# A change to a kernel

A Trainium2 kernel in Tile for eight cores. Each change is traced through the code before it is run; then its result is given, and at the end why.

## The inputs

From the reference program:

~~~python
kernel_name = 'mk_decoder_postln_d1_seqx_r4_0e3bf9'
~~~

The reference program's inputs, by name, type and shape, before any split over the cores:

~~~text
x: bfloat16 [8, 112, 512]
ctx_512: bfloat16 [8, 375, 128]
L0_attn_wq_down: bfloat16 [384, 512]
L0_attn_wq_up: bfloat16 [2048, 384]
L0_attn_wq_rope: bfloat16 [1024, 384]
L0_attn_q_norm_w: bfloat16 [384]
L0_attn_wkv_down: bfloat16 [128, 512]
L0_attn_kv_norm_w: bfloat16 [128]
L0_attn_wkv_up: bfloat16 [4096, 128]
L0_attn_wk_rope: bfloat16 [64, 512]
L0_attn_wo: bfloat16 [512, 2048]
L0_xattn_Wq: bfloat16 [512, 512]
L0_xattn_Wkv_expand: bfloat16 [1024, 128]
L0_xattn_Wout: bfloat16 [512, 512]
L0_ffn_gate_w: bfloat16 [512, 16]
L0_ffn_gate_b: bfloat16 [16]
L0_ffn_ew1: bfloat16 [16, 512, 128]
L0_ffn_eb1: bfloat16 [16, 128]
L0_ffn_ew2: bfloat16 [16, 128, 512]
L0_ffn_eb2: bfloat16 [16, 512]
L0_ffn_sw1: bfloat16 [2, 512, 2048]
L0_ffn_sb1: bfloat16 [2, 2048]
L0_ffn_sw2: bfloat16 [2, 2048, 512]
L0_ffn_sb2: bfloat16 [2, 512]
~~~

## The kernel

This version passes the check below. Parts that the changes do not touch are left out, as marked.

~~~python
import contextlib
import math
import ml_dtypes
import numpy as np
import concourse.bass as bass
import concourse.tile as tile
from concourse import mybir
from concourse.libnrt import PhysicalAddress, get_dma_mask_from_physical, logical_to_physical_core_id
BF = mybir.dt.bfloat16
F16 = mybir.dt.float16
F32 = mybir.dt.float32
ACT = mybir.ActivationFunctionType
ALU = mybir.AluOpType
AX = mybir.AxisListType
POOL = mybir.EngineType.Pool
T = 112
D = 512
# ... lines 18 to 20 left out
ARMS = 512
# ... lines 22 to 51 left out
        for two in range(2):
# ... lines 53 to 59 left out
def _peers(arm):
    base = arm.logical - arm.logical % 8
    out = []
    for r in range(8):
        pa = PhysicalAddress.from_phys(logical_to_physical_core_id(base + r, arm.node_id_4, trn_type="TRN2"))
        out.append((pa, get_dma_mask_from_physical(arm.pa.phys, pa.phys)))
    return out
def kernel(tc, ins, outs):
    nc = tc.nc
    out = outs[0]
    I = {k.replace("L0_", ""): v for k, v in ins.items()}
    V, S, P, G = nc.vector, nc.scalar, nc.tensor, nc.gpsimd
# ... lines 72 to 74 left out
    with contextlib.ExitStack() as st:
        pool = st.enter_context(tc.tile_pool(name="sb", bufs=1))
        wk = st.enter_context(tc.tile_pool(name="wk", bufs=2))
        pmm = st.enter_context(tc.tile_pool(name="pmm", bufs=4, space=bass.MemoryType.PSUM))
        ptp = st.enter_context(tc.tile_pool(name="ptp", bufs=2, space=bass.MemoryType.PSUM))
        pac = st.enter_context(tc.tile_pool(name="pac", bufs=1, space=bass.MemoryType.PSUM))
        def sb(shape, name, dt=BF):
            return pool.tile(shape, dt, name=name)
        def mm_t():
            return pmm.tile([128, 512], F32, name="mmp", tag="mm")
        def tp_t(dt=BF):
            return ptp.tile([128, 512 if dt == F32 else 1024], dt, name="tpp", tag="tp")
        def tm_t():
            return pmm.tile([128, 1024], BF, name="mmb", tag="mm")
        def acc_t(tag):
            return pac.tile([128, 512], F32, name="acc" + tag, tag="acc" + tag)
        S.preload_act_table_set("natural_log_exp_and_others")
        every = [sb([T, 4, D], f"every{h}") for h in range(2)]
        st.enter_context(tc.manual_schedule(engines=MANUAL))
# ... lines 94 to 96 left out
        wqd = sb([128, 3, 512], "wqd")
        wkd = sb([128, 2, 512], "wkd")
        nwb = sb([T, 512], "nwb")
        ctx = sb([T, 128], "ctx")
        gw = sb([128, 4, 16], "gw")
        gb = sb([T, 16], "gb")
        bia = sb([24, 128], "bia")
        b2 = sb([18, 512], "b2")
        sw1 = [sb([128, 4, 1024], f"sw1_{q}") for q in range(2)]
        sw2 = [sb([128, 8, 512], f"sw2_{q}") for q in range(2)]
        ew1 = sb([128, 8, 512], "ew1")
        ew2 = sb([128, 8, 512], "ew2")
        wkvu = sb([128, 8, 128], "wkvu")
        wqr = sb([128, 2, 384], "wqr")
        wos = sb([128, 4, 512], "wos")
        xwq = sb([128, 4, 128], "xwq")
        xwo = sb([128, 4, 128], "xwo")
        xwkv = sb([128, 2, 128], "xwkv")
        mineC = sb([128, 1280], "mineC", F16)
        scr = sb([1, 2], "scr", F16)
        wqu = sw2[1][:].rearrange("p a b -> p (a b)")[:, 0:1536].rearrange("p (k c) -> p k c", k=4)
        def load_ffn():
            nc.sync.dma_start(scr[:], agC[0:1, 0, 0:2])
            for q in range(2):
                src = I["ffn_sw1"][0, :, q * 1024 : (q + 1) * 1024].rearrange("(p k) h -> p k h", k=4)
                nc.sync.dma_start(sw1[q][:], src)
            for q in range(2):
                src = I["ffn_sw2"][0, q * 1024 : (q + 1) * 1024, :].rearrange("(j p) d -> p j d", p=128)
                nc.sync.dma_start(sw2[q][:], src)
            nc.sync.dma_start(ew1[:], I["ffn_ew1"].rearrange("e (p k) h -> p e (k h)", k=4))
            nc.sync.dma_start(ew2[:], I["ffn_ew2"].rearrange("e p d -> p e d"))
        wrv = I["attn_wk_rope"].rearrange("(i two) c -> two i c", two=2)
# ... lines 129 to 160 stand in the diff
        sinT = rope[:, T : 2 * T]
        cosN = rope[0:T, 2 * T : 2 * T + 32]
        sinN = rope[0:T, 2 * T + 32 : 2 * T + 96]
        warm = wk.tile([128, 512], BF, name="warm", bufs=1)
        V.memset(warm[:], 0.0)
        tp = tp_t(F32)
# ... lines 167 to 173 stand in the diff
            return t
        eps6 = const("eps6", 1e-6)
        eps5 = const("eps5", 1e-5)
        euler = const("euler", math.e)
        lsc = const("lsc", -0.5 * math.log(192.0))
# ... lines 179 to 184 left out
        id16 = sb([128, 128], "id16", F16)
        V.tensor_copy(id16[:], ident)
        a1 = [sb([128, 2, 3, 192], f"a1_{i}", F16) for i in range(4)]
        a2 = [sb([128, 2048], f"a2_{i}", F16) for i in range(4)]
        bo = [sb([128, 2048], f"bo_{i}", F16) for i in range(4)]
        agC = sb([128, 4, 1280], "agC", F16)
        x3 = sb([T, D], "x3")
# ... lines 192 to 194 left out
        a1f = [t[:].rearrange("p c ch f -> p (c ch f)") for t in a1]
# ... lines 196 to 199 left out
        def out_w(s):
            return bo[s][:]
        with tc.collective(
            replica_groups=[list(range(8))],
            shared_outs=[t[:] for t in (*a1[1:], *a2[1:], *bo[1:], agC, x2m, cx, ypm, *every)],
            sems=18,
        ) as cc:
            def piece(arm, src, dst, flip, k):
                pa = _peers(arm)[arm.logical % 8 ^ flip][0]
                return ([src], [bass.Dst(dst, rid=pa.rid, pnc=pa.pnc, write_sem=cc.sems[k].sem)])
            def send(*pieces):
# ... lines 211 to 238 stand in the diff
            for k in range(4):
                P.transpose(tp[:, k * T : (k + 1) * T], xs[:, k * 128 : (k + 1) * 128], ident[0:T, 0:T])
            xT = sb([128, 4, T], "xT")
            V.tensor_copy(xT[:].rearrange("p k t -> p (k t)"), tp[:, 0 : 4 * T])
# ... lines 243 to 256 stand in the diff
                P.matmul(ps2[0:T, 0:64], xT[:, k, :], wdT[:, k, 512:576], start=(k == 0), stop=(k == 3))
            tpr = tm_t()
            for i in range(6):
                P.transpose(tpr[:, i * 128 : (i + 1) * 128], wqr[:, i // 3, (i % 3) * 128 : (i % 3 + 1) * 128], ident)
            tv = tpr[:, 0:768].rearrange("p (i f) -> p i f", i=6)
            av = a1[0][:].rearrange("p c ch f -> p (c ch) f")
            junk = sb([T, 512], "junk")
            ss = sb([T, 2], "ss", F32)
            S.activation(junk[:, 0:384], ps[0:T, 0:384], ACT.Square, scale=1.0 / math.sqrt(384.0), accum_out=ss[:, 0:1])
            S.activation(junk[:, 384:512], ps[0:T, 384:512], ACT.Square, scale=1.0 / math.sqrt(128.0), accum_out=ss[:, 1:2])
            V.tensor_copy(av[:, :, 0:128], tv)
            V.tensor_copy(av[:, :, 128:192], tv[:, :, 0:64])
            lg = sb([T, 2], "lg", F32)
            S.activation(lg[:], ss[:], ACT.Ln, bias=eps6[0:T, :])
# ... lines 271 to 282 stand in the diff
            V.scalar_tensor_tensor(kvn[:], ps[0:T, 384:512], rst[:, 1:2], nwb[:, 384:512], ALU.mult, ALU.mult)
# ... lines 284 to 297 stand in the diff
                V.tensor_sub(krr[:, 2 + h, :, h, :], k1[:], krr[:, h, :, h, :])
            maskb = mask.unsqueeze(1).broadcast_to([T, 4, T])
            qaT = sb([128, 16, T], "qaT", F16)
            qhi = sb([128, 8, T], "qhi", F16)
            qlo = sb([128, 8, T], "qlo", F16)
            vv = sb([T, 16, 128], "vv", F16)
            y = acc_t("0")
            tiles = {}
            def f2(ap):
                return ap.rearrange("p a b -> p (a b)")
            def vproj(g):
                ps = mm_t()
                P.matmul(ps[0:T, :], kvcT[:], abs_w(g)[:, 1536:2048], start=True, stop=True)
                (S.copy if g % 2 else V.tensor_copy)(f2(vv[:, 4 * g : 4 * g + 4, :]), ps[0:T, :])
            def q_rope_mm(g):
                ps = mm_t()
                for sw in range(2):
                    for c in range(2):
                        for ch in range(3):
                            P.matmul(
                                ps[:, (2 * sw + c) * T : (2 * sw + c + 1) * T],
                                rope_w(g)[:, c, ch, 64 * sw : 64 * sw + 128],
                                qcT[:, ch, :],
                                start=(ch == 0),
                                stop=(ch == 2),
                            )
                tiles["qr", g] = ps
            def q_rope(g):
                ps = tiles["qr", g]
                t1 = wk.tile([128, 2, T], F32, name="t1")
                t2 = wk.tile([128, 2, T], F32, name="t2")
                V.tensor_mul(t1[:], ps[:, 0 : 2 * T].rearrange("p (c t) -> p c t", c=2), cosT.unsqueeze(1).broadcast_to([128, 2, T]))
                V.tensor_mul(
                    t2[:], ps[:, 2 * T : 4 * T].rearrange("p (c t) -> p c t", c=2), sinT.unsqueeze(1).broadcast_to([128, 2, T])
                )
                V.tensor_add(f2(t1[:]), f2(t1[:]), f2(t2[:]))
                S.copy(f2(qhi[:, 2 * g : 2 * g + 2, :]), f2(t1[:]))
                tiles["t1", g] = t1
            def q_low(g):
                V.tensor_sub(f2(qlo[:, 2 * g : 2 * g + 2, :]), f2(tiles["t1", g][:]), f2(qhi[:, 2 * g : 2 * g + 2, :]))
            def q_abs(g):
                ps = mm_t()
                for j in range(4):
                    for ch in range(3):
                        P.matmul(
                            ps[:, j * T : (j + 1) * T],
                            abs_w(g)[:, ch * 512 + j * 128 : ch * 512 + (j + 1) * 128],
                            qcT[:, ch, :],
                            start=(ch == 0),
                            stop=(ch == 2),
                        )
                S.copy(f2(qaT[:, 4 * g : 4 * g + 4, :]), ps[:, 0 : 4 * T])
            def scores(g):
                ps = mm_t()
                P.matmul(ps[0:T, 0 : 4 * T], ident[0:T, 0:T], maskb, start=True, stop=False)
                for v in range(2):
                    for c in range(2):
                        o = ps[0:T, 2 * c * T : 2 * (c + 1) * T]
                        P.matmul(o, qhi[:, 2 * g + c, :], kpad[:, 2 * v : 2 * v + 2, :], start=False, stop=False)
                for j in range(4):
                    P.matmul(ps[0:T, j * T : (j + 1) * T], qaT[:, 4 * g + j, :], kvcT[:], start=False, stop=False)
                for c in range(2):
# ... lines 360 to 415 stand in the diff
                    for j in range(4):
                        P.transpose(
                            tp[:, hh * 512 + j * 128 : hh * 512 + (j + 1) * 128],
                            wos[:, j, (2 * hf + hh) * 128 : (2 * hf + hh + 1) * 128],
                            ident,
# ... lines 421 to 465 stand in the diff
                for c in range(4):
                    P.matmul(
                        ps[:, c * T : (c + 1) * T],
                        agC[:, c // 2, 1024 + (c % 2) * 128 : 1152 + (c % 2) * 128],
                        ctxT[:],
# ... lines 471 to 532 stand in the diff
            x1T = sb([128, 4, T], "x1T", F16)
            V.tensor_copy(f2(x1T[:]), tp[:, 0 : 4 * T])
            V.tensor_sub(hl1[:, 1, :], x32[:], hl1[:, 0, :])
            qpT = sb([128, 4, T], "qpT", F16)
            busy(idle, 1)
            ps = acc_t("1")
            for c in range(4):
                for k in range(4):
                    P.matmul(
                        ps[:, c * T : (c + 1) * T],
                        agC[:, c, k * 128 : (k + 1) * 128],
                        x1T[:, k, :],
# ... lines 545 to 551 stand in the diff
            for c in range(4):
# ... lines 553 to 566 stand in the diff
                    sh[:],
                    sx[j][0:T, 0 : 4 * T].rearrange("p (j k) -> p j k", j=4),
                    nmx[j][:].unsqueeze(2).broadcast_to([T, 4, T]),
                )
                return sh
            def x_exp(j, sh):
                p = wk.tile([T, 4, T], F16, name=f"px{j}", bufs=1)
                if sh is not None:
                    S.activation(f2(p[:]), f2(sh[:]), ACT.Exp)
# ... lines 576 to 582 stand in the diff
                    P.transpose(tp[0:T, c * T : (c + 1) * T], px[j][:, c, :], id16[0:T, 0:T])
                pT = wk.tile([T, 4, T], F16, name=f"pTx{j}", bufs=1)
                copy(f2(pT[:]), tp[0:T, 0 : 4 * T])
                pTx[j] = pT
            def x_pv(j):
                for c in range(4):
                    h = 4 * c + j
                    P.matmul(po[c // 2][:, h % 8, :], pTx[j][:, c, :], v33[:, h, :], start=True, stop=True)
# ... lines 591 to 624 stand in the diff
                    P.transpose(
                        tp[:, i * T : (i + 1) * T], xon[:, 4 * c : 4 * c + 4, :].rearrange("p h d -> p (h d)"), id16[0:T, 0:T]
                    )
                tps.append(tp)
# ... lines 629 to 637 stand in the diff
            def x2_transposes(e):
                tp = tp_t(F16)
# ... lines 640 to 646 stand in the diff
                send(piece(arm, f2(x2T[:, 0:4, :]), f2(x2m[:]), 1, 12))
            cc.wait_inc(cc.sems[12], 16, acquire=[x2m[:]])
            units = [(0, 0), (0, 4), (0, 8)] + [(1, c) for c in range(0, 24, 4)] + [(0, 12), (0, 16), (0, 20)]
            ys = {}
            hps = {}
            hTs = {}
            def w1(u):
                who, first = units[u]
# ... lines 655 to 662 left out
            def gelu(u):
                who, first = units[u]
                hT = wk.tile([128, 4, T], BF, name="hT", bufs=4)
                for j in range(4):
                    n = first + j
                    S.activation(hT[:, j, :], hps[u][:, j * T : (j + 1) * T], ACT.Gelu, bias=b1[:, n : n + 1])
                if first >= 16:
                    hg = wk.tile([128, 4, T], BF, name="hG", bufs=4)
# ... lines 671 to 688 stand in the diff
            w1(1)
            ps = tp_t(F32)
            for k in range(8):
                P.matmul(ps[0:T, 0:16], x2T[:, k, :], gw[:, k % 4, :], start=(k == 0), stop=(k == 7))
            gelu(0)
            gl = sb([T, 16], "gl", F32)
            V.tensor_add(gl[:], ps[0:T, 0:16], gb[:])
# ... lines 696 to 698 left out
            V.tensor_scalar(ga[:], gl[:], top[:, 0:1], None, ALU.subtract)
            ge = sb([T, 16], "ge", F32)
            G.tensor_tensor(ge[:], euler[0:T, :].broadcast_to([T, 16]), ga[:], ALU.pow)
# ... lines 702 to 709 stand in the diff
            V.tensor_reduce(gs[:], ge[:], AX.X, ALU.add)
            gr = sb([T, 1], "gr", F32)
            V.reciprocal(gr[:], gs[:])
            gm = sb([T, 16], "gm", F32)
            V.tensor_scalar(gm[:], gl[:], top[:, 1:2], gr[:], ALU.is_ge, ALU.mult)
# ... lines 715 to 731 left out
            def combine():
# ... lines 733 to 736 left out
                for arm in tc.SwitchCoreId([POOL], n=ARMS):
                    h = arm.logical % 2
                    send(
                        piece(arm, cT[8 * (1 - h) : 8 * (1 - h) + 8, :], cx[:, 1, :], 1, 13),
                        piece(arm, cT[8 * h : 8 * h + 8, :], cx[:, 0, :], 0, 13),
                    )
# ... lines 743 to 749 stand in the diff
                    bcast(2 * u - 13)
                w1(u)
                gelu(u - 1)
                w2(u - 2)
                if u == 10:
                    half = sb([T, D], "half", F16)
                    V.tensor_copy(half[:], ys[1][0:T, :])
                    for arm in tc.SwitchCoreId([POOL], n=ARMS):
                        send(piece(arm, half[:], ypm[:], 1, 14))
                    cc.wait_inc(cc.sems[14], 16, acquire=[ypm[:]])
            gelu(11)
# ... lines 761 to 769 stand in the diff
                cc.remote_dma_fused(
                    [
                        bass.RemoteDMATransfer(
                            dma_engine_mask=m,
                            srcs=[x3[:]],
                            dsts=[bass.Dst(every[me // 4][:, me % 4, :], rid=pa.rid, pnc=pa.pnc, write_sem=cc.sems[16 + me // 4].sem)],
# ... lines 776 to 779 left out
                if me == 0:
                    for half, inc in ((0, 64), (1, 32)):
                        cc.wait_inc(cc.sems[16 + half], inc, acquire=[every[half][:]])
                        nc.sync.dma_start(out[4 * half : 4 * half + 4].rearrange("r t d -> t r d"), every[half][:])
~~~

## The check

Each version is built for the chip and then run in the instruction-level simulator with its race detector on. The run must end, and the outputs must be finite and agree with the reference within bounds. A version can fail by a data race, a semaphore race, a deadlock, NaN or inf, wrong values, a read of memory that it has not written, or a refusal by the build. The simulator fills memory that was never written with NaN and refuses most reads of bytes that still belong to an earlier tile. Tile gives a tile its slot at its first write; tiles of one tag take their slots in the order in which the code first writes them, while other ready work may be reordered; a deadlock over slots is found when the kernel is built.

## Change 1, to the kernel above

~~~diff
--- before.py
+++ after.py
@@ -129,32 +129,32 @@
         wqv = I["attn_wq_rope"].rearrange("(h hi two) c -> two hi h c", h=2, two=2)
         nc.sync.dma_start(con[:, 0:128], cdram[:, 0:128])
         nc.scalar.dma_start(xs[:], I["x"][0, :, :])
-        nc.sync.dma_start(wkd[:, 0, :], I["attn_wkv_down"][:, :])
-        nc.scalar.dma_start(wkd[0:32, 1, :], wrv[0])
-        nc.sync.dma_start(wqd[:, 0, :], I["attn_wq_down"][0:128, :])
+        nc.sync.dma_start(wqd[:], I["attn_wq_down"].rearrange("(j p) d -> p j d", p=128))
+        nc.scalar.dma_start(wkd[:, 0, :], I["attn_wkv_down"][:, :])
+        nc.sync.dma_start(wkd[0:32, 1, :], wrv[0])
         nc.scalar.dma_start(wkd[32:64, 1, :], wrv[1])
-        for j in range(1, 3):
-            nc.sync.dma_start(wqd[:, j, :], I["attn_wq_down"][128 * j : 128 * j + 128, :])
         for e in range(2):
             nc.sync.dma_start(wqr[64 * e : 64 * e + 64], wqv[e])
+        nc.sync.dma_start(wkvu[:], I["attn_wkv_up"].rearrange("(h p) c -> p h c", p=128))
+        nc.sync.dma_start(nwb[:, 0:384], I["attn_q_norm_w"].rearrange("(o e) -> o e", o=1).broadcast_to([T, 384]))
+        nc.sync.dma_start(nwb[:, 384:512], I["attn_kv_norm_w"].rearrange("(o e) -> o e", o=1).broadcast_to([T, 128]))
         nc.sync.dma_start(rope[0:T, 2 * T :], rdram[0:T, 2 * T :])
         nc.sync.dma_start(wqu, I["attn_wq_up"].rearrange("(h p) c -> p h c", p=128))
-        nc.sync.dma_start(nwb[:, 0:384], I["attn_q_norm_w"].rearrange("(o e) -> o e", o=1).broadcast_to([T, 384]))
-        nc.sync.dma_start(nwb[:, 384:512], I["attn_kv_norm_w"].rearrange("(o e) -> o e", o=1).broadcast_to([T, 128]))
-        nc.sync.dma_start(wkvu[:], I["attn_wkv_up"].rearrange("(h p) c -> p h c", p=128))
         nc.sync.dma_start(rope[:, 0 : 2 * T], rdram[:, 0 : 2 * T])
         nc.sync.dma_start(con[0:T, 128:240], cdram[0:T, 128:240])
-        nc.sync.dma_start(wos[:], I["attn_wo"].rearrange("(j p) c -> p j c", p=128))
-        nc.sync.dma_start(xwq[:], I["xattn_Wq"].rearrange("p (k c) -> p k c", k=4))
-        nc.sync.dma_start(xwkv[:], I["xattn_Wkv_expand"].rearrange("(k p) c -> p k c", p=128))
-        nc.sync.dma_start(xwo[:], I["xattn_Wout"].rearrange("(k p) c -> p k c", p=128))
-        nc.sync.dma_start(ctx[:], I["ctx_512"][0, 0:T, :])
-        nc.sync.dma_start(bia[0:16, :], I["ffn_sb1"].rearrange("s (j p) -> (s j) p", p=128))
-        nc.sync.dma_start(bia[16:24, :], I["ffn_eb1"][:, :])
-        nc.sync.dma_start(gw[:], I["ffn_gate_w"].rearrange("(p k) e -> p k e", k=4))
-        nc.sync.dma_start(gb[:], I["ffn_gate_b"].rearrange("(o e) -> o e", o=1).broadcast_to([T, 16]))
-        nc.sync.dma_start(b2[0:16, :], I["ffn_eb2"][:, :])
-        nc.sync.dma_start(b2[16:18, :], I["ffn_sb2"][:, :])
+        def load_wo():
+            nc.sync.dma_start(wos[:], I["attn_wo"].rearrange("(j p) c -> p j c", p=128))
+        def load_small():
+            nc.sync.dma_start(xwq[:], I["xattn_Wq"].rearrange("p (k c) -> p k c", k=4))
+            nc.sync.dma_start(xwkv[:], I["xattn_Wkv_expand"].rearrange("(k p) c -> p k c", p=128))
+            nc.sync.dma_start(xwo[:], I["xattn_Wout"].rearrange("(k p) c -> p k c", p=128))
+            nc.sync.dma_start(ctx[:], I["ctx_512"][0, 0:T, :])
+            nc.sync.dma_start(bia[0:16, :], I["ffn_sb1"].rearrange("s (j p) -> (s j) p", p=128))
+            nc.sync.dma_start(bia[16:24, :], I["ffn_eb1"][:, :])
+            nc.sync.dma_start(gw[:], I["ffn_gate_w"].rearrange("(p k) e -> p k e", k=4))
+            nc.sync.dma_start(gb[:], I["ffn_gate_b"].rearrange("(o e) -> o e", o=1).broadcast_to([T, 16]))
+            nc.sync.dma_start(b2[0:16, :], I["ffn_eb2"][:, :])
+            nc.sync.dma_start(b2[16:18, :], I["ffn_sb2"][:, :])
         ident = con[:, 0:128]
         mask = con[0:T, 128:240]
         cosT = rope[:, 0:T]
@@ -167,7 +167,7 @@
         def busy(out, n):
             for _ in range(n):
                 P.matmul(out[:, 0:512], warm[:, 0:128], warm[:], start=True, stop=True)
-        busy(tp, 8)
+        busy(tp, 7)
         def const(name, val):
             t = sb([128, 1], name, F32)
             V.memset(t[:], val)
@@ -211,28 +211,32 @@
                 cc.remote_dma_fused(
                     [bass.RemoteDMATransfer(dma_engine_mask=0xFFFF, pieces=list(pieces), alu_op=bass.HOSTGEN_ALU_COPY)]
                 )
-            def exchange():
+            def fan_out(arm, src, dsts, k):
+                send(piece(arm, src, dsts[2], 2, k), piece(arm, src, dsts[1], 1, k + 1))
+            def forward(arm, src, dst, wait, k, landed):
+                cc.wait_inc(cc.sems[wait], 16, acquire=[landed], block_collective=True)
+                send(piece(arm, src, dst, 1, k))
+            def exchange_queries():
+                a2f = [t[:] for t in a2]
+                for arm in tc.SwitchCoreId([POOL], n=ARMS):
+                    fan_out(arm, a1f[0], a1f, 0)
+                    fan_out(arm, a2f[0], a2f, 3)
+                    forward(arm, a1f[2], a1f[3], 0, 2, a1[2][:])
+                    forward(arm, a2f[2], a2f[3], 3, 5, a2f[2])
+                for i, buf in enumerate((a1, a2)):
+                    cc.wait_inc(cc.sems[3 * i + 1], 16, acquire=[buf[1][:]])
+                    cc.wait_inc(cc.sems[3 * i + 2], 16, acquire=[buf[3][:]])
+            def exchange_outputs():
+                bof = [t[:] for t in bo]
                 for arm in tc.SwitchCoreId([POOL], n=ARMS):
                     me = arm.logical % 8
-                    def both(src, dsts, k):
-                        send(piece(arm, src, dsts[2], 2, k), piece(arm, src, dsts[1], 1, k + 1))
-                    def forward(buf, k, j):
-                        cc.wait_inc(cc.sems[k], 16, acquire=[buf[2][:]], block_collective=True)
-                        flat = [t[:].rearrange("p a b c -> p (a b c)") if len(t.shape) == 4 else t[:] for t in buf[2:]]
-                        send(piece(arm, flat[0], flat[1], 1, j))
-                    both(a1f[0], a1f, 0)
-                    both(a2[0][:], [t[:] for t in a2], 3)
-                    forward(a1, 0, 2)
-                    forward(a2, 3, 5)
-                    both(bo[0][:], [t[:] for t in bo], 6)
+                    fan_out(arm, bof[0], bof, 6)
                     mine, over = agC[:, me % 4, :], agC[:, (me ^ 2) % 4, :]
                     send(piece(arm, mineC[:], mine, 2, 9), piece(arm, mineC[:], mine, 1, 10), piece(arm, mineC[:], mine, 0, 10))
-                    forward(bo, 6, 8)
-                    cc.wait_inc(cc.sems[9], 16, acquire=[agC[:]], block_collective=True)
-                    send(piece(arm, over, over, 1, 11))
-                for i, buf in enumerate((a1, a2, bo)):
-                    cc.wait_inc(cc.sems[3 * i + 1], 16, acquire=[buf[1][:]])
-                    cc.wait_inc(cc.sems[3 * i + 2], 16, acquire=[buf[3][:]])
+                    forward(arm, bof[2], bof[3], 6, 8, bof[2])
+                    forward(arm, over, over, 9, 11, agC[:])
+                cc.wait_inc(cc.sems[7], 16, acquire=[bo[1][:]])
+                cc.wait_inc(cc.sems[8], 16, acquire=[bo[3][:]])
                 cc.wait_inc(cc.sems[10], 32, acquire=[agC[:]])
                 cc.wait_inc(cc.sems[11], 16, acquire=[agC[:]])
             tp = tp_t()
@@ -243,14 +247,14 @@
             wdT = sb([128, 4, 576], "wdT")
             ps = acc_t("0")
             ps2 = acc_t("1")
-            for j in (3, 4, 0, 1, 2):
+            for j in (0, 1, 2, 3, 4):
                 tp = tm_t() if j < 3 else tp_t()
                 n = 64 if j == 4 else 128
                 for k in range(4):
                     src = wqd[:, j, k * 128 : (k + 1) * 128] if j < 3 else wkd[0:n, j - 3, k * 128 : (k + 1) * 128]
                     P.transpose(tp[:, k * 128 : k * 128 + n], src, ident[0:n, 0:n])
                 tv = tp[:, 0:512].rearrange("p (k n) -> p k n", k=4)
-                (S.copy if j in (3, 0) else V.tensor_copy)(wdT[:, :, j * 128 : j * 128 + n], tv[:, :, 0:n])
+                (S.copy if j in (0, 3) else V.tensor_copy)(wdT[:, :, j * 128 : j * 128 + n], tv[:, :, 0:n])
             for k in range(4):
                 P.matmul(ps[0:T, :], xT[:, k, :], wdT[:, k, 0:512], start=(k == 0), stop=(k == 3))
             for k in range(4):
@@ -271,12 +275,6 @@
             rst = sb([T, 2], "rst", F32)
             S.activation(rst[:, 0:1], lg[:, 0:1], ACT.Exp, scale=-0.5, bias=lsc[0:T, :])
             S.activation(rst[:, 1:2], lg[:, 1:2], ACT.Exp, scale=-0.5)
-            k1 = sb([T, 2, 32], "k1", F32)
-            k2 = sb([T, 2, 32], "k2", F32)
-            V.tensor_mul(k1[:], ps2[0:T, 0:64].rearrange("p (two i) -> p two i", two=2), cosN.unsqueeze(1).broadcast_to([T, 2, 32]))
-            V.tensor_mul(k2[:, 0, :], ps2[0:T, 32:64], sinN[:, 0:32])
-            V.tensor_mul(k2[:, 1, :], ps2[0:T, 0:32], sinN[:, 32:64])
-            V.tensor_add(k1[:], k1[:], k2[:])
             qn = sb([T, 384], "qn", F16)
             kvn = sb([T, 128], "kvn", F16)
             V.scalar_tensor_tensor(qn[:], ps[0:T, 0:384], rst[:, 0:1], nwb[:, 0:384], ALU.mult, ALU.mult)
@@ -284,14 +282,32 @@
             qcT = sb([128, 3, T], "qcT", F16)
             kvcT = sb([128, T], "kvcT", F16)
             kpad = sb([128, 4, T], "kpad", F16)
-            busy(acc_t("1"), 4)
+            def absorb(ch, copy):
+                pa = mm_t() if ch < 3 else tm_t()
+                for hh in range(4):
+                    o = pa[:, hh * 128 : hh * 128 + 128]
+                    if ch < 3:
+                        P.matmul(o, wqu[:, hh, ch * 128 : (ch + 1) * 128], wkvu[:, 2 * hh, :], start=True, stop=True)
+                    else:
+                        P.transpose(o, wkvu[:, 2 * hh + 1, :], ident)
+                copy(a2[0][:, ch * 512 : (ch + 1) * 512], pa[:, 0:512])
+            busy(tp_t(F32), 2)
+            absorb(3, S.copy)
             tp = tp_t(F16)
             for j in range(3):
                 P.transpose(tp[:, j * T : (j + 1) * T], qn[:, j * 128 : (j + 1) * 128], id16[0:T, 0:T])
             P.transpose(tp[:, 3 * T : 4 * T], kvn[:], id16[0:T, 0:T])
-            busy(acc_t("1"), 2)
             V.tensor_copy(qcT[:].rearrange("p k t -> p (k t)"), tp[:, 0 : 3 * T])
             S.copy(kvcT[:], tp[:, 3 * T : 4 * T])
+            absorb(0, S.copy)
+            k1 = sb([T, 2, 32], "k1", F32)
+            k2 = sb([T, 2, 32], "k2", F32)
+            V.tensor_mul(k1[:], ps2[0:T, 0:64].rearrange("p (two i) -> p two i", two=2), cosN.unsqueeze(1).broadcast_to([T, 2, 32]))
+            V.tensor_mul(k2[:, 0, :], ps2[0:T, 32:64], sinN[:, 0:32])
+            V.tensor_mul(k2[:, 1, :], ps2[0:T, 0:32], sinN[:, 32:64])
+            V.tensor_add(k1[:], k1[:], k2[:])
+            absorb(1, V.tensor_copy)
+            absorb(2, S.copy)
             for h in range(2):
                 V.tensor_copy(krr[:, h, :, h, :], k1[:])
             for h in range(2):
@@ -360,56 +376,67 @@
                     o = ps[0:T, 2 * c * T : 2 * (c + 1) * T]
                     P.matmul(o, qlo[:, 2 * g + c, :], kpad[:, 0:2, :], start=False, stop=(c == 1))
                 tiles["s", g] = ps
-            def row_max(g):
-                nm = wk.tile([T, 4], F32, name="nm")
+            def part(kind, g, js, shape, dt):
+                if js[0] == 0:
+                    tiles[kind, g] = wk.tile(shape, dt, name=kind)
+                return tiles[kind, g]
+            ALL4 = (0, 1, 2, 3)
+            def row_max(g, js=ALL4):
+                nm = part("nm", g, js, [T, 4], F32)
+                a, n = js[0], len(js)
                 V.tensor_reduce(
-                    nm[:], tiles["s", g][0:T, 0 : 4 * T].rearrange("p (j k) -> p j k", j=4), AX.X, ALU.max, negate=True
+                    nm[:, a : a + n],
+                    tiles["s", g][0:T, a * T : (a + n) * T].rearrange("p (j k) -> p j k", j=n),
+                    AX.X,
+                    ALU.max,
+                    negate=True,
                 )
-                tiles["nm", g] = nm
-            def exps(g):
+            def exps(g, js=ALL4):
                 ps, nm = tiles["s", g], tiles["nm", g]
-                p = wk.tile([T, 4, T], F16, name="p")
-                z = wk.tile([T, 4], F32, name="z")
-                for j in range(4):
+                p = part("p", g, js, [T, 4, T], F16)
+                z = part("z", g, js, [T, 4], F32)
+                for j in js:
                     S.activation(
                         p[:, j, :], ps[0:T, j * T : (j + 1) * T], ACT.Exp, bias=nm[:, j : j + 1], accum_out=z[:, j : j + 1]
                     )
-                tiles["p", g] = (p, z)
-            def normalise(g):
-                p, z = tiles["p", g]
-                rz = wk.tile([T, 4], F32, name="rz")
-                V.reciprocal(rz[:], z[:])
-                pn = wk.tile([T, 4, T], F16, name="pn")
-                for j in range(4):
+            def normalise(g, js=ALL4):
+                p, z = tiles["p", g], tiles["z", g]
+                rz = part("rz", g, js, [T, 4], F32)
+                pn = part("pn", g, js, [T, 4, T], F16)
+                a, n = js[0], len(js)
+                V.reciprocal(rz[:, a : a + n], z[:, a : a + n])
+                for j in js:
                     V.tensor_scalar_mul(pn[:, j, :], p[:, j, :], rz[:, j : j + 1])
-                tiles["pn", g] = pn
-            def transp(g):
+            def transp(g, js=ALL4, copy=V.tensor_copy):
                 tp = tp_t(F16)
-                for j in range(4):
+                a, n = js[0], len(js)
+                for j in js:
                     P.transpose(tp[0:T, j * T : (j + 1) * T], tiles["pn", g][:, j, :], id16[0:T, 0:T])
-                pT = wk.tile([T, 4, T], F16, name="pT")
-                V.tensor_copy(f2(pT[:]), tp[0:T, 0 : 4 * T])
-                tiles["pT", g] = pT
-            def pv(g):
+                pT = part("pT", g, js, [T, 4, T], F16)
+                copy(f2(pT[:, a : a + n, :]), tp[0:T, a * T : (a + n) * T])
+            def pv(g, js=ALL4, copy=S.copy):
                 pT = tiles["pT", g]
-                po = acc_t("1")
-                for j in range(4):
+                if js[0] == 0:
+                    tiles["po", g] = acc_t("1")
+                po = tiles["po", g]
+                a, n = js[0], len(js)
+                for j in js:
                     P.matmul(po[:, j * T : (j + 1) * T], vv[:, 4 * g + j, :], pT[:, j, :], start=True, stop=True)
-                oT = wk.tile([128, 4, T], F16, name="oT")
-                S.copy(f2(oT[:]), po[:, 0 : 4 * T])
-                tiles["o", g] = oT
-            def oproj(g):
+                oT = part("oT", g, js, [128, 4, T], F16)
+                copy(f2(oT[:, a : a + n, :]), po[:, a * T : (a + n) * T])
+            def oproj(g, js=ALL4, halves=1):
                 if g == 0:
                     P.matmul(y[0:T, :], ident[0:T, 0:T], xs[:], start=True, stop=False)
-                for j in range(4):
-                    h = 4 * g + j
-                    P.matmul(
-                        y[0:T, :],
-                        tiles["o", g][:, j, :],
-                        out_w(g)[:, j * 512 : (j + 1) * 512],
-                        start=False,
-                        stop=(h == 15),
-                    )
+                w = 512 // halves
+                for h in range(halves):
+                    for j in js:
+                        P.matmul(
+                            y[0:T, h * w : (h + 1) * w],
+                            tiles["oT", g][:, j, :],
+                            out_w(g)[:, j * 512 + h * w : j * 512 + (h + 1) * w],
+                            start=False,
+                            stop=(g == 3 and j == 3 and h == halves - 1),
+                        )
             def out_cols(hf):
                 tp = tm_t()
                 for hh in range(2):
@@ -421,45 +448,40 @@
                         )
                 (S.copy if hf else V.tensor_copy)(bo[0][:, hf * 1024 : (hf + 1) * 1024], tp[:])
             q_rope_mm(0)
+            q_rope(0)
+            nc.sync.dma_start(scr[:], qcT[0:1, 0, 0:2])
+            load_wo()
             tp = tp_t(F16)
             for v in range(4):
                 P.transpose(tp[:, v * T : (v + 1) * T], krr[:, v].rearrange("p a b c -> p (a b c)"), id16[0:T, 0:T])
             S.copy(kpad[:].rearrange("p k t -> p (k t)"), tp[:, 0 : 4 * T])
-            q_rope(0)
-            for ch in range(4):
-                pa = mm_t() if ch < 3 else tm_t()
-                for hh in range(4):
-                    o = pa[:, hh * 128 : hh * 128 + 128]
-                    if ch < 3:
-                        P.matmul(o, wqu[:, hh, ch * 128 : (ch + 1) * 128], wkvu[:, 2 * hh, :], start=True, stop=True)
-                    else:
-                        P.transpose(o, wkvu[:, 2 * hh + 1, :], ident)
-                (S.copy if ch % 2 else V.tensor_copy)(a2[0][:, ch * 512 : (ch + 1) * 512], pa[:, 0:512])
             q_abs(0)
-            out_cols(0)
+            nc.sync.dma_start(scr[:], qaT[0:1, 0, 0:2])
+            load_small()
             q_low(0)
             scores(0)
             row_max(0)
-            out_cols(1)
             exps(0)
             vproj(0)
-            tp = tm_t()
-            for k in range(4):
-                P.transpose(tp[:, k * 128 : (k + 1) * 128], xwq[:, k, :], ident)
-                P.transpose(tp[:, 512 + k * 128 : 640 + k * 128], xwo[:, k, :], ident)
-            V.tensor_copy(mineC[:, 0:1024], tp[:])
-            tp = tp_t()
-            for k in range(2):
-                P.transpose(tp[:, k * 128 : (k + 1) * 128], xwkv[:, k, :], ident)
-            P.transpose(tp[:, 256 : 256 + T], ctx[:], ident[0:T, 0:T])
-            P.transpose(tp[:, 384:408], bia[:], ident[0:24, 0:24])
-            S.copy(mineC[:, 1024:1280], tp[:, 0:256])
+            out_cols(0)
+            out_cols(1)
+            exchange_queries()
+            def late_prep():
+                tp = tm_t()
+                for k in range(4):
+                    P.transpose(tp[:, k * 128 : (k + 1) * 128], xwq[:, k, :], ident)
+                    P.transpose(tp[:, 512 + k * 128 : 640 + k * 128], xwo[:, k, :], ident)
+                V.tensor_copy(mineC[:, 0:1024], tp[:])
+                tp = tp_t()
+                for k in range(2):
+                    P.transpose(tp[:, k * 128 : (k + 1) * 128], xwkv[:, k, :], ident)
+                P.transpose(tp[:, 256 : 256 + T], ctx[:], ident[0:T, 0:T])
+                P.transpose(tp[:, 384:408], bia[:], ident[0:24, 0:24])
+                S.copy(mineC[:, 1024:1280], tp[:, 0:256])
+                S.copy(ctxT[:], tp[:, 256 : 256 + T])
+                V.tensor_copy(b1[:], tp[:, 384:408])
             ctxT = sb([128, T], "ctxT")
-            S.copy(ctxT[:], tp[:, 256 : 256 + T])
             b1 = sb([128, 24], "b1", F32)
-            V.tensor_copy(b1[:], tp[:, 384:408])
-            exchange()
-            load_ffn()
             xkT = sb([128, 4, T], "xkT", F16)
             def xkeys():
                 ps = mm_t()
@@ -471,62 +493,86 @@
                         start=True,
                         stop=True,
                     )
-                S.copy(f2(xkT[:]), ps[:, 0 : 4 * T])
+                S.activation(f2(xkT[:]), ps[:, 0 : 4 * T], ACT.Copy, scale=1.0 / math.sqrt(32.0))
             def xvals():
                 ps = mm_t()
                 P.matmul(ps[0:T, :], ctxT[:], agC[:, 2:4, 1024:1280], start=True, stop=True)
                 V.tensor_copy(v33[:, :, 0:32], ps[0:T, :].rearrange("p (h d) -> p h d", h=16))
-            for g in range(4):
-                if g > 0:
-                    scores(g)
-                    row_max(g)
-                    transp(g - 1)
-                    exps(g)
-                if g < 3:
-                    q_rope_mm(g + 1)
-                    q_rope(g + 1)
+            q_rope_mm(1)
+            q_rope(1)
+            late_prep()
+            exchange_outputs()
+            load_ffn()
+            q_low(1)
+            normalise(0)
+            q_abs(1)
+            vproj(1)
+            for g in range(1, 3):
+                scores(g)
+                row_max(g)
+                transp(g - 1)
+                exps(g)
+                q_rope_mm(g + 1)
+                q_rope(g + 1)
                 if g > 1:
                     oproj(g - 2)
-                if g > 0:
-                    pv(g - 1)
+                pv(g - 1)
                 normalise(g)
-                if g < 3:
-                    q_low(g + 1)
-                    q_abs(g + 1)
-                    vproj(g + 1)
+                q_low(g + 1)
+                q_abs(g + 1)
+                vproj(g + 1)
+            A, B = (0, 1), (2, 3)
+            scores(3)
+            row_max(3, A)
+            exps(3, A)
+            row_max(3, B)
+            transp(2)
+            exps(3, B)
+            oproj(1)
+            pv(2, copy=V.tensor_copy)
+            normalise(3, A)
+            transp(3, A)
+            oproj(2)
+            normalise(3, B)
+            pv(3, A)
+            transp(3, B)
             xkeys()
+            oproj(3, A)
+            pv(3, B)
             xvals()
-            oproj(2)
-            transp(3)
-            pv(3)
-            oproj(3)
+            oproj(3, B, 2)
             def layernorm(yps, nm):
-                st6 = sb([T, 6], "st" + nm, F32)
-                V.bn_stats(st6[:], yps)
+                st6 = sb([T, 2, 6], "st" + nm, F32)
+                for h in range(2):
+                    V.bn_stats(st6[:, h, :], yps[:, 256 * h : 256 * h + 256])
                 mv = sb([T, 2], "mv" + nm, F32)
                 V.bn_aggr(mv[:], st6[:])
-                rs = sb([T, 1], "rs" + nm, F32)
                 l = sb([T, 1], "l" + nm, F32)
                 S.activation(l[:], mv[:, 1:2], ACT.Ln, bias=eps5[0:T, :])
+                rs = sb([T, 1], "rs" + nm, F32)
                 S.activation(rs[:], l[:], ACT.Exp, scale=-0.5)
-                return mv[:, 0:1], rs
+                nmr = sb([T, 1], "nmr" + nm, F32)
+                V.scalar_tensor_tensor(nmr[:], mv[:, 0:1], -1.0, rs[:], ALU.mult, ALU.mult)
+                return mv[:, 0:1], rs, nmr
+            def norm(o, yps, stats):
+                mu, rs, nmr = stats
+                V.tensor_scalar(o[:, 0:256], yps[:, 0:256], mu, rs[:], ALU.subtract, ALU.mult)
+                S.activation(o[:, 256:512], yps[:, 256:512], ACT.Identity, bias=nmr[:], scale=rs[:])
             def norm_hi(yps, nm, table=None):
-                mu, rs = layernorm(yps, nm)
+                stats = layernorm(yps, nm)
+                hl = sb([T, 2, D], "hl" + nm, F16)
+                norm(hl[:, 0, :], yps, stats)
                 if table:
                     S.preload_act_table_set(table)
-                hl = sb([T, 2, D], "hl" + nm, F16)
-                V.tensor_scalar(hl[:, 0, :], yps, mu, rs[:], ALU.subtract, ALU.mult)
-                nmr = sb([T, 1], "nmr" + nm, F32)
-                V.scalar_tensor_tensor(nmr[:], mu, -1.0, rs[:], ALU.mult, ALU.mult)
                 x32 = sb([T, D], "x32" + nm, F32)
-                S.activation(x32[:], yps, ACT.Identity, bias=nmr[:], scale=rs[:])
+                S.activation(x32[:], yps, ACT.Identity, bias=stats[2][:], scale=stats[1][:])
                 return hl, x32
             hl1, x32 = norm_hi(y[0:T, :], "1")
             sx = [mm_t() for _ in range(4)]
             for j in range(4):
                 P.matmul(sx[j][0:T, 0 : 4 * T], ident[0:T, 0:T], maskb, start=True, stop=False)
             idle = acc_t("1")
-            busy(idle, 5)
+            busy(idle, 3)
             tp = tp_t(F16)
             for k in range(4):
                 P.transpose(tp[:, k * T : (k + 1) * T], hl1[:, 0, k * 128 : (k + 1) * 128], id16[0:T, 0:T])
@@ -545,7 +591,7 @@
                         start=(k == 0),
                         stop=(k == 3),
                     )
-            V.tensor_scalar_mul(f2(qpT[:]), ps[:, 0 : 4 * T], 1.0 / math.sqrt(32.0))
+            V.tensor_copy(f2(qpT[:]), ps[:, 0 : 4 * T])
             y = acc_t("0")
             for e in range(2):
                 P.matmul(y[0:T, :], id16[0:T, 0:T], hl1[:, e, :], start=(e == 0), stop=False)
@@ -553,14 +599,14 @@
                 for j in range(4):
                     rows = slice(32 * j, 32 * j + 32)
                     P.matmul(sx[j][0:T, c * T : (c + 1) * T], qpT[rows, c, :], xkT[rows, c, :], start=False, stop=(c == 3))
-            nmx, px = [], []
+            nmx, px = {}, {}
             pTx = {}
             def x_max(j):
                 nm = wk.tile([T, 4], F32, name=f"nmx{j}", bufs=1)
                 V.tensor_reduce(
                     nm[:], sx[j][0:T, 0 : 4 * T].rearrange("p (j k) -> p j k", j=4), AX.X, ALU.max, negate=True
                 )
-                nmx.append(nm)
+                nmx[j] = nm
             def x_shift(j):
                 sh = wk.tile([T, 4, T], F32, name="sh")
                 V.tensor_add(
@@ -576,7 +622,7 @@
                 else:
                     for c in range(4):
                         S.activation(p[:, c, :], sx[j][0:T, c * T : (c + 1) * T], ACT.Exp, bias=nmx[j][:, c : c + 1])
-                px.append(p)
+                px[j] = p
             def x_transp(j, copy):
                 tp = tp_t(F16)
                 for c in range(4):
@@ -591,34 +637,33 @@
             idle = acc_t("1")
             busy(idle, 4)
             x_max(0)
+            x_exp(0, None)
             x_max(1)
-            sh1 = x_shift(1)
-            x_exp(0, None)
-            x_exp(1, sh1)
-            x_max(2)
+            x_exp(1, None)
             x_max(3)
             sh3 = x_shift(3)
-            x_transp(0, S.copy)
-            busy(idle, 1)
+            x_exp(3, sh3)
+            x_max(2)
+            x_exp(2, None)
+            po = [t[0:T, 0:264].rearrange("p (h d) -> p h d", h=8) for t in (mm_t(), mm_t())]
+            x_transp(0, V.tensor_copy)
+            busy(idle, 2)
             x_transp(1, V.tensor_copy)
             busy(idle, 1)
-            x_exp(2, None)
-            x_exp(3, sh3)
-            po = [t[0:T, 0:264].rearrange("p (h d) -> p h d", h=8) for t in (acc_t("1"), mm_t())]
             x_pv(0)
+            x_transp(3, V.tensor_copy)
             x_pv(1)
+            busy(idle, 1)
             x_transp(2, V.tensor_copy)
-            x_transp(3, V.tensor_copy)
+            x_pv(3)
             x_pv(2)
-            x_pv(3)
             xon = sb([T, 16, 32], "xon", F16)
-            idle = mm_t()
             tps = []
             for u in range(2):
                 rz = wk.tile([T, 8], F32, name="rzx")
                 V.reciprocal(rz[:], po[u][:, :, 32])
                 V.tensor_mul(xon[:, 8 * u : 8 * u + 8, :], po[u][:, :, 0:32], rz[:].unsqueeze(2).broadcast_to([T, 8, 32]))
-                busy(idle, 2 - u)
+                busy(idle, 1)
                 tp = tp_t(F16)
                 for i in range(2):
                     c = 2 * u + i
@@ -629,9 +674,17 @@
             for u in range(2):
                 oT = wk.tile([128, 2, T], F16, name="oTx")
                 (V.tensor_copy if u else S.copy)(f2(oT[:]), tps[u][:, 0 : 2 * T])
-                for i in range(2):
-                    c = 2 * u + i
-                    P.matmul(y[0:T, :], oT[:, i, :], agC[:, c, 512:1024], start=False, stop=(c == 3))
+                for h in range(u + 1):
+                    cols = slice(256 * h, 256 * h + 256) if u else slice(0, 512)
+                    for i in range(2):
+                        c = 2 * u + i
+                        P.matmul(
+                            y[0:T, cols],
+                            oT[:, i, :],
+                            agC[:, c, 512 + cols.start : 512 + cols.stop],
+                            start=False,
+                            stop=(c == 3 and h == 1),
+                        )
             hl2, x32 = norm_hi(y[0:T, :], "2", "gelu_and_others")
             x2T = sb([128, 8, T], "x2T", F16)
             x2v = hl2[:].rearrange("t e (p k) -> t e k p", k=4)
@@ -640,7 +693,7 @@
                 for k in range(4):
                     P.transpose(tp[:, k * T : (k + 1) * T], x2v[:, e, k, :], id16[0:T, 0:T])
                 V.tensor_copy(f2(x2T[:, 4 * e : 4 * e + 4, :]), tp[:, 0 : 4 * T])
-            busy(idle, 7)
+            busy(idle, 4)
             x2_transposes(0)
             busy(idle, 1)
             for arm in tc.SwitchCoreId([POOL], n=ARMS):
@@ -671,18 +724,15 @@
                     V.tensor_mul(hg[:], hT[:], cb[:, first - 16 : first - 12, who, :])
                     hT = hg
                 hTs[u] = hT
-            def w2(u):
+            def w2(u, halves=1):
                 who, first = units[u]
-                for j in range(4):
-                    n = first + j
-                    w = sw2[n // 8][:, n % 8, :] if n < 16 else ew2[:, n - 16, :]
-                    P.matmul(
-                        ys[who][0:T, :],
-                        hTs[u][:, j, :],
-                        w,
-                        start=(who == 1 and n == 0),
-                        stop=(n == 23),
-                    )
+                step = 512 // halves
+                for h in range(halves):
+                    cols = slice(h * step, (h + 1) * step)
+                    for j in range(4):
+                        n = first + j
+                        w = sw2[n // 8][:, n % 8, cols] if n < 16 else ew2[:, n - 16, cols]
+                        P.matmul(ys[who][0:T, cols], hTs[u][:, j, :], w, start=(who == 1 and n == 0), stop=(n == 23 and h == halves - 1))
             w1(0)
             V.tensor_sub(hl2[:, 1, :], x32[:], hl2[:, 0, :])
             x2_transposes(1)
@@ -702,8 +752,7 @@
             w1(2)
             gelu(1)
             y = ys[0] = acc_t("0")
-            for e in range(2):
-                P.matmul(y[0:T, :], id16[0:T, 0:T], hl2[:, e, :], start=(e == 0), stop=False)
+            P.matmul(y[0:T, :], id16[0:T, 0:T], hl2[:, 0, :], start=True, stop=False)
             ys[1] = acc_t("1")
             w2(0)
             gs = sb([T, 1], "gs", F32)
@@ -743,7 +792,7 @@
                 cc.wait_inc(cc.sems[13], 32, acquire=[cx[:]])
                 P.matmul(y[0:T, :], cT[:], b2[:], start=False, stop=False)
             for u in range(4, 12):
-                if u == 5:
+                if u == 6:
                     combine()
                 if u in (7, 8):
                     bcast(2 * u - 14)
@@ -761,9 +810,8 @@
             S.preload_act_table_set("natural_log_exp_and_others")
             w2(10)
             P.matmul(y[0:T, :], id16[0:T, 0:T], ypm[:], start=False, stop=False)
-            w2(11)
-            mu, rs = layernorm(y[0:T, :], "3")
-            V.tensor_scalar(x3[:], y[0:T, :], mu, rs[:], ALU.subtract, ALU.mult)
+            w2(11, 2)
+            norm(x3, y[0:T, :], layernorm(y[0:T, :], "3"))
             for arm in tc.SwitchCoreId([POOL, mybir.EngineType.SP], n=ARMS):
                 pa, m = _peers(arm)[0]
                 me = arm.logical % 8
~~~

### Trace

1. Hunks, in order.
 - Loads: `wqd` becomes one DMA; `wkd` and `wkvu` move. `wos` goes into `load_wo`, the small weights into `load_small`.
 - `busy(tp, 7)`.
 - `exchange` is split into `exchange_queries` (sems 0-5) and `exchange_outputs` (sems 6-11).
 - The `wdT` loop runs 0..4.
 - The `k1`/`k2` work moves behind `absorb(0)`. `absorb` fills `a2[0]` through tag `mm`.
 - Attention helpers take `js`. Tiles `nm,p,z,rz,pn,pT,oT` come from `part`, and group 3 is split into A and B.
 - Two `scr` gates, `late_prep`, and the 1/sqrt(32) moves to `xkT`.
 - Layernorm uses two `bn_stats`; `norm` is split over V and S.
 - Cross attention: order 0,1,3,2, `po` both from `mm`, `idle` stays on `acc1`, and `y` is finished in halves.
 - FFN: `w2` halves, the `hl2[:, 1, :]` residual is dropped, `combine` runs at u=6, and `norm` writes `x3`.

2. Loads. `"(j p) d -> p j d", p=128` puts source row 128j+p at `wqd[p, j]`, which is what the three old DMAs did. `wkd[0:32,1]`, `wkd[32:64,1]` and `wkd[:,0]` all remain. `wos` is first read in `out_cols(0)`, after `load_wo()`. `xwq`, `xwo`, `xwkv`, `ctx` and `bia` are first printed as read in `late_prep()`, after `load_small()`. `gw`, `gb` and `b2` are read much later. Every moved load precedes its reader.

3. Can the gates hang the sync queue? `scr` reads `qcT[0:1, 0, 0:2]`, written by `V.tensor_copy(qcT...)` earlier, which needs `wqd`, `wkd`, `xs`, `nwb` and `con`, all queued before the gate. The second gate reads `qaT[0:1, 0, 0:2]`, inside the `4*0:4*0+4` that `q_abs(0)` writes; this needs `a2[0]`, from `wqu` and `wkvu`, queued earlier. Both sides are F16, so there is no cast on a hardware queue. The three `scr` writes touch one tile, so Tile orders them. No cycle.

4. The `wdT` loop: j=0,1,2 take `tm_t`, j=3,4 take `tp_t`. At j=4, n=64, columns 512:576 are written. Every column 0:576 is filled before the `ps` matmuls. The order alone changed.

5. `absorb`: ch 3 transposes `wkvu[:, 2*hh+1, :]` into four 128-column blocks, copied to `a2[0][:, 1536:2048]`. Chunks 0, 1 and 2 fill 0:1536. All 2048 columns are written before `q_abs(0)` and before `exchange_queries()`. `wqu` lies in `sw2[1]`, which `load_ffn` overwrites; that DMA is traced later, and Tile tracks the write after read.

6. Is `ps2` (tag `acc1`, one slot) still alive when `k1` reads it? The old `busy(acc_t("1"), ...)` calls stood after the k1 work and are gone; filler now uses `tp_t(F32)`. The next `acc1` tile is written in `pv(0)`, after the k1/k2 reads. The removal was necessary to the move, and it is complete.

7. Exchange. Sems 0 and 3: each flip-2 peer sends 16; `forward(arm, a1f[2], a1f[3], 0, 2, ...)` waits 16 and sends on sem 2. Waits on 1, 2, 4, 5 follow. Outputs: 6, 7, 8 for `bo`; 9 gets 16 from flip 2; 10 gets 16 from flip 1 and 16 from self, waited at 32; 11 gets 16 from the forwarded `over`. For me=5: mine is slot 1, over is slot 3, sent to core 4. Each sem has one purpose and the old count.

8. Can the cores lock each other? `exchange_outputs` needs `mineC`, from `late_prep`, which stands on PE behind `q_rope_mm(1)`, which needs the remote `a1[1]`. That arrival needs the peer's `a1[0]`, which is local work. No core's queries depend on any outputs, so the chain ends. `ctxT` and `b1` are bound before `late_prep()` is called.

9. Attention loop. Before it: q_low(1), normalise(0), q_abs(1), vproj(1). g=1: scores(1), transp(0) (`pn0` exists), exps(1), q_rope(2), pv(0), normalise(1). g=2: q_rope(3), oproj(0), pv(1), then q_low(3), q_abs(3) and vproj(3). After: scores(3), transp(2), oproj(1), pv(2), oproj(2). Slots, two each: `oT2` needs `oT0` released, and oproj(0) precedes; `oT3` needs `oT1`, and oproj(1) precedes. `pn3` needs `pn1`, read in transp(1) at g=2; `p3` needs `p1`, read in normalise(1). Each release precedes the new first write in program order.

10. Group 3 halves. A writes `nm[:,0:2]`, `p`, `z`, then `pn`, `pT`; B creates nothing, since `js[0]` is 2. `transp(3, B)` takes a new `tp` and both writes and reads columns 2T:4T. `pv(3, B)` reuses `po3`; its `start=True` clears bits, not data, and A's columns never accumulate again. V's and S's reads of `tiles["s",3]` share a bank, as do the PE write and the S copy on `po3`; these are dependencies within one tensor, which Tile orders per bank.

11. `y`: `start=True` only on the full-width `xs` matmul; later halves add to set bits. `oproj(3, B, 2)` covers j=2,3 in 0:256, then 256:512. `stop` falls only on the last half; the Trainium skill's PSUM page says `last_mm` has no observable effect on hardware, so there the first half's sums are complete.

12. `layernorm`: two 256-wide statistics fill `st6[T,2,6]`, aggregated over equal counts. `norm` on S computes rs*y - mu*rs, matching V's half. `nmr` is written before `norm`. Identity is in every table set as filler, and Ln/Exp come before the gelu preload. Growth is a few dozen bytes.

13. Scaling: `S.activation(..., ACT.Copy, scale=...)` is affine before the function; `qpT` is now unscaled. The product is the same, and the magnitudes suit F16.

14. Does `po` starve? The four `sx` tiles hold all four `mm` slots. `po` is first written in `x_pv(0)`, after `x_exp(0)` and `x_exp(1)` were traced, with `x_max` 0 and 1 before them; two slots are free by then. px/nmx are dicts, so order 3 before 2 indexes rightly. `po` columns 0:264 take 1056 bytes, one bank. `idle` on `acc1` is last written at the `busy(idle, 1)` before the x2m send; `ys[1]` takes that slot later.

15. Output projection: u=0 uses 0:512 for c=0,1; u=1 uses both halves for c=2,3, with `agC` columns 512:768 and 768:1024. Complete.

16. FFN. Does `combine` at u=6 come before its users? `bcast(0)` runs at u=7; the first gated unit is 7 (first=16), gelu'd at u=8 after bcast(3). The insides of `combine` and `bcast` are partly left out. The `b2` matmul still precedes the last `w2`. `w2(11, 2)`: n=20..23 in both halves, who=0, no start.

17. Dropping the low residual leaves an F16 rounding, about 2^-11 relative, while `x3` is bf16 (about 2^-9). `hl2[:,1,:]` is still computed for `x2_transposes(1)`. The error stays below the output's own rounding.

18. Weighing: no fault followed from the printed lines. The riskiest new access is `po` taking two `mm` slots while `sx` fills all four; the `x_exp(0)` and `x_exp(1)` lines ahead of `x_pv(0)` close it. Residual doubt lies in the left-out lines and in the build accepting the Copy scale and the three-dimensional `bn_aggr` input. The forecast is that the version will pass.

Verdict before the run: it passes the check (chance of passing: 84 in 100).

### Result

The version passed the check.

## Why change 1 passed

A near version deadlocked:

~~~text
concourse.bass_interp.DeadlockException: Deadlock detected!
Tile acc1_273 (needed by I-274, InstMatmult from kernel.py::169) is waiting for a slot of tag 'acc1' (without tag= or offset=, a tile's tag is its name) of pool 'pac' (bufs=1); all of that tag's slots are held by acc1_209.
If the tiles on a line above must be live at the same time, raise bufs= for their tag or give some of them another tag.
Core 0, ins I-275, InstMatmult from kernel.py::169 deadlocked waiting for instruction I-274, InstMatmult from kernel.py::169 to start in instruction I-275
[cut]
~~~

From that version to this one (the hunks that bear on the fault; 6 others are left out):

~~~diff
--- before.py
+++ after.py
@@ -288,5 +292,5 @@
                         P.transpose(o, wkvu[:, 2 * hh + 1, :], ident)
                 copy(a2[0][:, ch * 512 : (ch + 1) * 512], pa[:, 0:512])
-            busy(acc_t("1"), 2)
+            busy(tp_t(F32), 2)
             absorb(3, S.copy)
             tp = tp_t(F16)
~~~

The easiest place to break was the single slot of tag `acc1`. `ps2 = acc_t("1")` holds the key-rope projection, and this change moves its readers, the `k1`/`k2` multiplies on `ps2`, behind `absorb(0, S.copy)`. Any new `acc1` tile first written before those reads must wait for `ps2`.

The near version had `busy(acc_t("1"), 2)` just before `absorb(3, S.copy)`. Its message says `acc1_273`, needed by I-274 from the matmul in `busy`, waits for the slot held by `acc1_209`; the only `acc1` tile that the printed code makes earlier is `ps2`. The printed order gives the cycle: the filler waits for the `k1`/`k2` reads; those stand on Vector behind the `qcT` copy; that copy needs the transposes of `qn`, which stand on TensorE behind the filler.

This version writes `busy(tp_t(F32), 2)`. Tag `tp` has two slots, and its two tiles just before the filler are released by the `wdT` copies, which wait for nothing later. The next `acc1` tile is then `pv(0)`'s, after the `ps2` reads.

In the original kernel the filler stood after those reads. The deciding rule, a tile waits until its tag has a free slot, is in the message; `bufs=1` is in the code and the message. The build found the cycle, so no program reached a chip.

The trace in hindsight. The forecast was right. Step 6 decided it: it asked whether `ps2` is still alive in the one-slot tag and closed on `tp_t(F32)` and `pv(0)`. It did not follow the Vector and TensorE order that would make an `acc1` filler there a cycle, and step 18 ranked the `po` slots as riskiest instead.

One number is off: step 17 gives bf16 a rounding of 2^-9, but by the half-step measure that gives F16 2^-11 it is 2^-8, which only strengthens that step's conclusion. Recounted: 264 × 4 = 1056 bytes, unit 7 has `first` 16, and `me`=5 uses slots 1 and 3.

Step 8 rested on left-out `rope_w`, step 16 on the left-out parts of `combine` and `bcast`; step 13's F16 magnitudes were a guess. The pass settles, for the simulator, the build's acceptance of the scaled Copy and of the three-dimensional `bn_aggr` input.

To carry over. When reads of a PSUM tile in a `bufs=1` tag are moved later, check every tile of that tag first written before the new place, throwaway filler matmuls included, and follow whether the moved reads themselves stand behind that filler.
